# A change to a kernel

A Trainium2 kernel in raw Bass for eight cores. Each change is traced through the code before it is run; then its result is given, and at the end why.

## The inputs

From the reference program:

~~~python
kernel_name = 'mk_seq_preln_d1_jaxref_1024_ce47e1'
~~~

The reference program's inputs, by name, type and shape, before any split over the cores:

~~~text
L0_attn_x: float32 [16, 2048, 1024]
L0_attn_Wq: float32 [1024, 1024]
L0_attn_Wk: float32 [1024, 1024]
L0_attn_Wv: float32 [1024, 1024]
L0_attn_Wf1: float32 [1024, 128]
L0_attn_Wf2: float32 [128, 1024]
L0_attn_Wbeta: float32 [1024, 8]
L0_attn_Wog1: float32 [1024, 128]
L0_attn_Wog2: float32 [128, 1024]
L0_attn_norm_w: float32 [1024]
L0_attn_Wo: float32 [1024, 1024]
L0_ffn_w1: float32 [1024, 4096]
L0_ffn_b1: float32 [4096]
L0_ffn_w2: float32 [4096, 1024]
L0_ffn_b2: float32 [1024]
~~~

## The kernel

This version passes the check below. Parts that the changes do not touch are left out, as marked.

~~~python
import numpy as np
import ml_dtypes
from contextlib import ExitStack
import concourse.bass as bass
import concourse.mybir as mybir
from concourse.bass_utils import run_bass_kernel_spmd
F32 = mybir.dt.float32
BF16 = mybir.dt.bfloat16
AF = mybir.ActivationFunctionType
ALU = mybir.AluOpType
BF = ml_dtypes.bfloat16
AX = mybir.AxisListType.X
BATCH, NCORES, SEQ, D, H, HD = 16, 8, 2048, 1024, 8, 128
C, MACRO, FFN = 64, 256, 4096
SEQ_PER_CORE = BATCH // NCORES
NSUB, MACROS_PER_SEQ = MACRO // 128, SEQ // MACRO
NM = SEQ_PER_CORE * MACROS_PER_SEQ
EPS_LN, EPS_K, EPS_RMS = 1e-5, 1e-6, 1e-6
TOK = 128
NMA = SEQ // TOK
U = 32
WEIGHTS = [("Wq", [D, D]), ("Wk", [D, D]), ("Wv", [D, D]),
# ... lines 23 to 26 left out
def build_program():
    nc = bass.Bass("TRN2", target_bir_lowering=False)
    x_h = nc.dram_tensor("x", [SEQ_PER_CORE, SEQ, D], F32, kind="ExternalInput")
    wh = {nm: nc.dram_tensor(nm, shp, F32, kind="ExternalInput") for nm, shp in WEIGHTS}
    out_h = nc.dram_tensor("out", [SEQ_PER_CORE, SEQ, D], F32, kind="ExternalOutput")
    x2_dram = nc.dram_tensor("x2scratch", [SEQ_PER_CORE, SEQ, D], F32, kind="Internal")
    wbf = {nm: nc.dram_tensor(f"wbf_{nm}", [128, 8 * D], BF16, kind="Internal")
           for nm in ("Wq", "Wk", "Wv", "Wo")}
    for nm, shp in (("w1", [D, FFN]), ("w2", [FFN, D])):
        wbf[nm] = nc.dram_tensor(f"wbf_{nm}", shp, BF16, kind="Internal")
# ... lines 37 to 56 left out
    with ExitStack() as ctx:
        def sb(cx, name, shape, dt=F32):
            return cx.enter_context(nc.sbuf_tensor(name, shape, dt))
        def sem(name):
            return ctx.enter_context(nc.semaphore(name))
        PS = [ctx.enter_context(nc.psum_tensor(f"PB{i}", [128, 512], F32)) for i in range(8)]
        ident = sb(ctx, "ident", [128, 128], BF16)
        IDB = ident[:]
        def psb(i):
            return PS[i][:].bitcast(BF16)
        bank_full = [sem(f"bank_full{i}") for i in range(8)]
        bank_read = [sem(f"bank_read{i}") for i in range(8)]
        RING_D, RING_P, RING_C = (0, 1, 2), (3, 4), (5, 6, 7)
        USE, fills, turns = {}, [0] * 8, {}
        def next_bank(ring, *key):
            turn = turns.get(ring, 0)
            turns[ring] = turn + 1
            b = ring[turn % len(ring)]
            fills[b] += 1
            USE[key] = (b, fills[b])
            return b, fills[b]
# ... lines 78 to 82 left out
        d_wv, d_ffn, d_vh, d_x2 = sem("d_wv"), sem("d_ffn"), sem("d_vh"), sem("d_x2")
        a_ln, a_sq, a_lam, a_e, a_dc, a_rv = (sem(n) for n in (
            "a_ln", "a_sq", "a_lam", "a_e", "a_dc", "a_rv"))
        a_s0b, a_ysq, a_rms = (sem(n) for n in ("a_s0b", "a_ysq", "a_rms"))
        v_set, v_wo, v_ln, v_xn, v_cmp, v_lm, v_el, v_t16 = (sem(n) for n in (
            "v_set", "v_wo", "v_ln", "v_xn", "v_cmp", "v_lm", "v_el", "v_t16"))
        v_tr, v_sp, v_t21, v_x64, v_scan, v_c, v_hl = (sem(n) for n in (
            "v_tr", "v_sp", "v_t21", "v_x64", "v_scan", "v_c", "v_hl"))
        g_set, g_mul, g_dec, g_v, g_gate, g_t, g_z = (sem(n) for n in (
            "g_set", "g_mul", "g_dec", "g_v", "g_gate", "g_t", "g_z"))
        with ExitStack() as ca:
            WA = sb(ca, "WA", [128, 8 * D], BF16)
            WB = sb(ca, "WB", [128, 8 * D], BF16)
# ... lines 96 to 117 left out
            NE = 2
            E = [sb(ca, f"E{i}", [128, 8 * (C + 1)]) for i in range(NE)]
# ... lines 120 to 125 left out
            TT = sb(ca, "TT", [128, U * 128], BF16)
            Tn = sb(ca, "Tn", [128, U * 128], BF16)
            Vh = sb(ca, "Vh", [128, U * 128], BF16)
            gate = sb(ca, "gate", [128, 2048], BF16)
            gtmp = sb(ca, "gtmp", [128, 512])
            S0f = sb(ca, "S0f", [128, 16 * HD])
            S0b = sb(ca, "S0b", [128, 16 * HD], BF16)
# ... lines 133 to 137 left out
            R = sb(ca, "R", [128, 16 * 128], BF16)
            W = sb(ca, "W", [128, 16 * 128], BF16)
            RR = sb(ca, "RR", [128, MACRO], BF16)
            rst = sb(ca, "rst", [8, MACRO])
            cc = sb(ca, "cc", [128, 64])
            ceb = sb(ca, "ceb", [128, 32])
            tosteps = sb(ca, "tosteps", [128, 256])
            dcol = sb(ca, "dcol", [128, 64])
# ... lines 146 to 148 left out
            cmpT = gtmp[:].bitcast(BF16)
            def un(t, w):
                return t.rearrange("p (u w) -> p u w", w=w)
            M3, TT3, Tn3, Kt3, B3 = un(Mb, 128), un(TT[:], 128), un(Tn[:], 128), un(Kt[:], 128), un(Bt[:], 128)
# ... lines 153 to 155 left out
            def two_steps(t, lo, n):
                a = t[:]
                return bass.AP(a.tensor, a.offset + lo, [list(a.ap[0]), [C + 1, 8], [1, n], [1, 2]])
# ... lines 159 to 186 left out
            def pe_gate(e, m):
                ob, on = USE["fo", m]
                e.wait_ge(bank_read[ob], on)
                for hp in range(4):
                    b, n = next_bank(RING_D, "gt", m, hp)
                    if n > 1:
                        e.wait_ge(bank_read[b], n - 1)
                    for h2 in range(2):
                        h = 2 * hp + h2
                        t = e.matmul(PS[b][:, h2 * 256:(h2 + 1) * 256], Wog2[:, h * 128:(h + 1) * 128],
                                     foh[m % 2][:, 256:512], start=True, stop=True)
                    t.then_inc(bank_full[b], 1)
# ... lines 199 to 274 left out
            def pe_steps(e, m):
                b, n = next_bank(RING_D, "cs", m)
                e.wait_ge(bank_read[b], n - 1)
                e.wait_ge(v_c, 3 * (m + 1))
                for c in range(2):
                    t = e.matmul(PS[b][:, c * 16:(c + 1) * 16], tosteps[:, c * 128:(c + 1) * 128],
                                 ceb[:, 16:32], start=True, stop=True)
                t.then_inc(bank_full[b], 1)
            def pe_merge(e, m):
# ... lines 284 to 287 left out
                for nm, hp in order:
# ... lines 289 to 293 left out
                    elif nm == "U1":
                        zb, zn = USE["Z1", m, hp]
                        e.wait_ge(bank_read[zb], zn)
                        if hp == 0 and m:
                            e.wait_ge(g_z, m)
                        lhs, rhs = Tn, R
                    elif nm == "Z2":
                        e.wait_ge(v_x64, 4 * m + hp + 1)
                        lhs, rhs = Mb, X64
                    else:
                        zb, zn = USE["Z2", m, hp]
                        e.wait_ge(bank_read[zb], zn)
                        e.wait_ge(v_t21, 4 * m + hp + 1)
                        lhs, rhs = Tn, R
                    for i in range(8):
                        u = 8 * hp + i
                        t = e.matmul(PS[b][:, i * 64:(i + 1) * 64], lhs[:, u * 128:(u + 1) * 128],
                                     rhs[:, u * 64:(u + 1) * 64], start=True, stop=True)
                    t.then_inc(bank_full[b], 1)
            def pe_chain(e, m):
                if m == 0:
                    e.wait_ge(v_set, 3)
                for c in range(2):
                    for g in range(4):
                        b, n = next_bank(RING_C, "R", m, c, g)
                        if n > 1:
                            e.wait_ge(bank_read[b], n - 1)
                        if m or c:
                            e.wait_ge(a_s0b, 4 * (2 * m + c - 1) + g + 1)
                        for i in range(4):
                            a = 4 * g + i
                            u = 2 * a + c
                            t = e.matmul(PS[b][:, i * 128:(i + 1) * 128], Bt[:, u * 128:(u + 1) * 128],
                                         S0b[:, a * 128:(a + 1) * 128], start=True, stop=True)
                        t.then_inc(bank_full[b], 1)
                    for g in range(4):
                        b, n = next_bank(RING_C, "W", m, c, g)
                        e.wait_ge(bank_read[b], n - 1)
                        rb, rn = USE["R", m, c, g]
                        e.wait_ge(bank_read[rb], rn)
                        ub, un_ = USE["U2", m, g]
                        e.wait_ge(bank_read[ub], un_)
                        for i in range(4):
                            a = 4 * g + i
                            u = 2 * a + c
                            t = e.matmul(PS[b][:, i * 128:(i + 1) * 128], TT[:, u * 128:(u + 1) * 128],
                                         R[:, a * 128:(a + 1) * 128], start=True, stop=True)
                        t.then_inc(bank_full[b], 1)
                    for g in range(4):
                        b, n = next_bank(RING_C, "S", m, c, g)
                        e.wait_ge(bank_read[b], n - 1)
                        wb, wn = USE["W", m, c, g]
                        e.wait_ge(bank_read[wb], wn)
                        kb, kn = USE["Kt", m, g]
                        e.wait_ge(bank_read[kb], kn)
                        for i in range(4):
                            a = 4 * g + i
                            u = 2 * a + c
                            t = e.matmul(PS[b][:, i * 128:(i + 1) * 128], Ktm[:, u * 128:(u + 1) * 128],
                                         W[:, a * 128:(a + 1) * 128], start=True, stop=True)
                        t.then_inc(bank_full[b], 1)
                        if g % 2:
                            half = g // 2
                            b, n = next_bank(RING_C, "O", m, c, half)
                            e.wait_ge(bank_read[b], n - 1)
                            for hp in (2 * half, 2 * half + 1):
                                qb, qn = USE["Aq", m, hp]
                                e.wait_ge(bank_read[qb], qn)
                            for i in range(8):
                                a = 8 * half + i
                                u = 2 * a + c
                                e.matmul(PS[b][:, i * 64:(i + 1) * 64], S0b[:, a * 128:(a + 1) * 128],
                                         qd[:, u * 64:(u + 1) * 64], start=True, stop=False)
                                t = e.matmul(PS[b][:, i * 64:(i + 1) * 64], W[:, a * 128:(a + 1) * 128],
                                             Aq[:, u * 64:(u + 1) * 64], start=False, stop=True)
                            t.then_inc(bank_full[b], 1)
            def pe_lt(e, m):
                e.wait_ge(v_xn, 2 * (m + 1))
                for g in range(2):
                    b, n = next_bank(RING_D, "lt", m, g)
                    if n > 1:
                        e.wait_ge(bank_read[b], n - 1)
                    for i in range(8):
                        kk, s = 4 * g + i // 2, i % 2
                        t = e.transpose(psb(b)[:, i * 128:(i + 1) * 128],
                                        xn[:, s * D + kk * 128:s * D + (kk + 1) * 128], IDB)
                    t.then_inc(bank_full[b], 1)
            def pe_rs(e, m):
                b, n = next_bank(RING_D, "rs", m)
                e.wait_ge(bank_read[b], n - 1)
                for h in range(8):
                    e.wait_ge(a_ysq, 4 * m + h // 2 + 1)
                    t = e.matmul(PS[b][:, 0:MACRO], rowsum[:, 127 - h:255 - h],
                                 R[:, h * MACRO:(h + 1) * MACRO], start=(h == 0), stop=(h == 7))
                t.then_inc(bank_full[b], 1)
# ... lines 389 to 412 left out
            def pe_a(e):
                e.wait_ge(d_const, 16 * 6)
                e.wait_ge(v_set, 2)
                pe_lt(e, 0)
                for it in range(-1, NMA):
# ... lines 418 to 434 left out
            def dve_ln(e, m):
# ... lines 436 to 448 left out
                for s in range(2):
                    e.tensor_scalar(xn[:, s * D:(s + 1) * D], xs[:, s * D:(s + 1) * D],
                                    lncol[:, 24 + 2 * s:25 + 2 * s], lncol[:, 30 + s:31 + s],
                                    ALU.subtract, ALU.mult).then_inc(v_xn, 1)
            def dve_lt(e, m):
                for g in range(2):
                    b, n = USE["lt", m, g]
                    e.wait_ge(bank_full[b], n)
                    e.tensor_copy(lnT[:, g * 1024:(g + 1) * 1024], psb(b)).then_inc(bank_read[b], 1)
            def dve_M(e, m):
# ... lines 459 to 462 left out
                for i in range(8):
# ... lines 464 to 466 left out
                    cb = cc[:, 32 * (m % 2) + u:32 * (m % 2) + u + 4].unsqueeze(2).broadcast_to((128, 4, 128))
                    e.tensor_tensor(M3[:, u:u + 4, :], un(PS[b][:], 128), cb, ALU.mult).then_inc(bank_read[b], 1)
                mb = mask[:].unsqueeze(1).broadcast_to((128, 8, C))
                for hp in range(4):
                    b, n = USE["Aq", m, hp]
                    e.wait_ge(bank_full[b], n)
                    e.tensor_tensor(un(Aq[:, hp * 512:(hp + 1) * 512], C), un(PS[b][:], C), mb,
                                    ALU.mult).then_inc(bank_read[b], 1)
            def dve_lanes(e, m):
                for i in range(8):
# ... lines 477 to 486 left out
                for j in range(31):
# ... lines 488 to 491 left out
                    if j:
                        e.wait_ge(v_el, 62 * m + 2 * j)
                    e.tensor_tensor(t3, tj, lj, ALU.mult).then_inc(v_el, 1)
                    e.wait_ge(v_el, 62 * m + 2 * j + 1)
                    e.tensor_tensor(T3[:, 0:j + 1, j + 1:32], T3[:, 0:j + 1, j + 1:32], t3,
                                    ALU.add).then_inc(v_el, 1)
                e.wait_ge(v_el, 62 * (m + 1))
                e.tensor_copy(T16, Tl[:]).then_inc(v_t16, 1)
# ... lines 500 to 520 left out
            def dve_scan(e, m):
                for hp in range(4):
                    sl = slice(hp * 8 * (C + 1), (hp + 1) * 8 * (C + 1))
                    e.wait_ge(a_lam, 8 * m + 2 * hp + 2)
                    e.tensor_tensor_scan(lam[:, sl], keep[:], lam[:, sl], 0.0, ALU.mult,
                                         ALU.add).then_inc(v_scan, 1)
            def dve_c(e, m):
                b, n = USE["ss", m]
                eb, en = USE["be", m]
                e.wait_ge(bank_read[eb], en)
                e.tensor_scalar(ceb[:, 0:16], ceb[:, 0:16], 1.0, None, ALU.add).then_inc(v_c, 1)
                e.wait_ge(v_c, 3 * m + 1)
                e.wait_ge(bank_full[b], n)
                e.wait_ge(a_rv, 2 * m + 2)
                if m:
                    cb, cn = USE["cs", m - 1]
                    e.wait_ge(bank_full[cb], cn)
                e.scalar_tensor_tensor(ceb[:, 16:32], PS[b][:, 0:16], EPS_K, ceb[:, 0:16],
                                       ALU.add, ALU.mult).then_inc(bank_read[b], 1)
                e.wait_ge(bank_read[b], n)
                e.reciprocal(ceb[:, 16:32], ceb[:, 16:32]).then_inc(v_c, 1)
                e.wait_ge(v_c, 3 * m + 2)
                e.tensor_scalar(ceb[:, 16:32], ceb[:, 16:32], -2.0, None, ALU.mult).then_inc(v_c, 1)
            def dve_steps(e, m):
                b, n = USE["cs", m]
                e.wait_ge(bank_full[b], n)
                e.tensor_copy(cc[:, 32 * (m % 2):32 * (m % 2) + 32].rearrange("p (h s c) -> p c s h", h=8, s=2),
                              PS[b][:, 0:32].rearrange("p (c s h) -> p c s h", c=2, s=2)).then_inc(bank_read[b], 1)
            def dve_merge(e, m):
                for hp in range(4):
                    us = slice(8 * hp, 8 * hp + 8)
                    b, n = USE["U1", m, hp]
                    p3 = un(PS[b][:], 64)
                    e.wait_ge(bank_full[b], n)
                    e.tensor_copy(TT3[0:32, us, 32:64], p3[0:32, :, 0:32])
                    e.tensor_copy(TT3[64:96, us, 96:128], p3[64:96, :, 32:64]).then_inc(bank_read[b], 1)
                    e.wait_ge(bank_read[b], n)
                    if m:
                        zb, zn = USE["Z2", m - 1, hp]
                        e.wait_ge(bank_full[zb], zn)
                    e.tensor_copy(X64_3[64:128, us, :], TT3[64:128, us, 64:128]).then_inc(v_x64, 1)
                    e.transpose(Tn3[32:64, us, 0:32], TT3[0:32, us, 32:64]).then_inc(v_t21, 1)
            def dve_chain(e, m):
                p = 32 * (m % 2)
                for c in range(2):
                    for g in range(4):
                        b, n = USE["R", m, c, g]
                        e.wait_ge(bank_full[b], n)
                        if c == 0:
                            e.wait_ge(d_vh, 64 * (m + 1))
                            zb, zn = USE["U2", m, g]
                            e.wait_ge(bank_full[zb], zn)
                        else:
                            zb, zn = USE["W", m, 0, g]
                            e.wait_ge(bank_full[zb], zn)
                        for i in range(4):
                            a = 4 * g + i
                            u = 2 * a + c
                            h, s = a // 2, a % 2
                            vo = ((2 * s + c) * 8 + h) * 128
                            t = e.scalar_tensor_tensor(R[:, a * 128:(a + 1) * 128],
                                                       PS[b][:, i * 128:(i + 1) * 128],
                                                       cc[:, p + u:p + u + 1], Vh[:, vo:vo + 128],
                                                       ALU.mult, ALU.add)
                        t.then_inc(bank_read[b], 1)
                    for g in range(4):
                        b, n = USE["S", m, c, g]
                        e.wait_ge(bank_full[b], n)
                        e.wait_ge(g_dec, 4 * (2 * m + c) + g + 1)
                        for i in range(4):
                            a = 4 * g + i
                            u = 2 * a + c
                            t = e.scalar_tensor_tensor(S0f[:, a * 128:(a + 1) * 128],
                                                       PS[b][:, i * 128:(i + 1) * 128],
                                                       dcol[:, p + u:p + u + 1],
                                                       S0f[:, a * 128:(a + 1) * 128], ALU.mult, ALU.add)
                        t.then_inc(bank_read[b], 1)
                        if g % 2:
                            half = g // 2
                            b, n = USE["O", m, c, half]
                            e.wait_ge(bank_full[b], n)
                            if c == 0 and half == 0:
                                e.wait_ge(g_gate, 4 * (m + 1))
                                if m:
                                    ob, on = USE["wo", m - 1, 3]
                                    e.wait_ge(bank_full[ob], on)
                                if m + 1 < NMA:
                                    sb_, sn = USE["ss", m + 1]
                                    e.wait_ge(bank_full[sb_], sn)
                            ya = y[:].rearrange("p (a c t) -> p a c t", c=2, t=C)[:, 8 * half:8 * half + 8, c, :]
                            ga = gate[:].rearrange("p (a c t) -> p a c t", c=2, t=C)[:, 8 * half:8 * half + 8, c, :]
                            e.tensor_tensor(ya, un(PS[b][:], C), ga, ALU.mult).then_inc(bank_read[b], 1)
            def dve_hl(e, m):
                e.wait_ge(a_rms, 2 * (m + 1))
                if m:
                    b, n = USE["bc", m - 1, 3]
                    e.wait_ge(bank_full[b], n)
                else:
                    e.wait_ge(g_set, 5)
                e.tensor_copy(RR[0:8, :], rst[:]).then_inc(v_hl, 1)
                e.wait_ge(v_hl, 2 * m + 1)
                e.tensor_tensor(RR[32:40, :], rst[:], RR[0:8, :], ALU.subtract).then_inc(v_hl, 1)
            def dve_out(e, m):
                for hp in range(4):
# ... lines 625 to 627 left out
                    yh = y[:, hp * 512:(hp + 1) * 512]
                    e.tensor_tensor(yh, PS[b][:], yh, ALU.mult).then_inc(bank_read[b], 1)
                e.wait_ge(d_xr, 32 * (m + 1))
                for i in range(4):
                    b, n = USE["wo", m, i]
                    e.wait_ge(bank_full[b], n)
                    xr = Mx[:, i * 512:(i + 1) * 512]
                    e.tensor_tensor(xr, PS[b][:], xr, ALU.add).then_inc(bank_read[b], 1)
            def dve_a(e):
                for i, val in enumerate((EPS_LN, EPS_K, EPS_RMS, 1.0)):
                    t = e.memset(epsc[:, i:i + 1], val)
                t.then_inc(v_set, 1)
                e.memset(onescol[:], 1.0).then_inc(v_set, 1)
                dve_ln(e, 0)
                dve_lt(e, 0)
                e.wait_ge(d_nw, 16)
                for kp in range(4):
                    e.wait_ge(d_stage[kp % 2], 16 * (kp // 2 + 1))
                    for k2 in range(2):
                        kk = 2 * kp + k2
                        t = e.tensor_scalar((Ktm if kk < 4 else Bt)[:, (kk % 4) * D:(kk % 4 + 1) * D],
                                            (S0f if kp % 2 == 0 else Mx)[:, k2 * D:(k2 + 1) * D],
                                            nw[:, kk:kk + 1], None, ALU.mult)
                    t.then_inc(v_wo, 1)
                e.wait_ge(v_wo, 4)
                e.memset(S0f[:], 0.0)
                e.memset(S0b[:], 0.0).then_inc(v_set, 1)
                for it in range(-1, NMA):
                    if it >= 0:
# ... lines 657 to 676 left out
            def act_ln(e, m):
                e.wait_ge(v_ln, 6 * (m + 1))
                e.activation(lncol[:, 28:30], lncol[:, 25:29:2], AF.Ln, bias=epsc[:, 0:1]).then_inc(a_ln, 1)
                e.wait_ge(a_ln, 2 * m + 1)
                if m:
                    e.wait_ge(v_xn, 2 * m)
                e.activation(lncol[:, 30:32], lncol[:, 28:30], AF.Exp, scale=-0.5).then_inc(a_ln, 1)
            def act_Kt(e, m):
                for hp in range(4):
                    b, n = USE["Kt", m, hp]
                    e.wait_ge(bank_full[b], n)
                    if m:
                        sb_, sn = USE["S", m - 1, 1, hp]
                        e.wait_ge(bank_full[sb_], sn)
                    elif hp == 0:
                        e.wait_ge(d_wos, 32)
                    e.copy(Ktm[:, hp * 1024:(hp + 1) * 1024], psb(b)).then_inc(bank_read[b], 1)
            def act_gate(e, m):
                for hp in range(4):
                    b, n = USE["gt", m, hp]
                    e.wait_ge(bank_full[b], n)
                    if m or hp:
                        e.wait_ge(g_gate, 4 * m + hp)
                    if m and hp == 0:
                        e.wait_ge(v_sp, m)
                    e.activation(gtmp[:], PS[b][:], AF.Tanh, scale=0.5).then_inc(bank_read[b], 1)
            def act_dense(e, m):
                for hp in range(4):
# ... lines 705 to 722 left out
                e.wait_ge(bank_full[b], n)
                e.copy(foh[m % 2][:], PS[b][:]).then_inc(bank_read[b], 1)
                for i in range(4):
                    b, n = USE["v", m, i]
                    e.wait_ge(bank_full[b], n)
                    if m and i == 0:
                        e.wait_ge(d_vh, 64 * m)
                    e.activation(v[:, i * 512:(i + 1) * 512], PS[b][:], AF.Silu).then_inc(bank_read[b], 1)
            def act_f(e, m):
                b, n = USE["be", m]
                e.wait_ge(bank_full[b], n)
                if m:
                    e.wait_ge(v_c, 3 * m)
                e.activation(ceb[:, 0:16], PS[b][:, 0:16], AF.Exp, scale=-1.0).then_inc(bank_read[b], 1)
                for hp in range(4):
                    b, n = USE["f2", m, hp]
# ... lines 739 to 741 left out
                    l3 = lam3[:, 8 * hp:8 * hp + 8, 1:C + 1]
                    e.activation(l3, un(PS[b][:], C), AF.Exp, scale=-1.0).then_inc(bank_read[b], 1)
                    e.wait_ge(bank_read[b], n)
                    e.activation(l3, l3, AF.Ln, bias=epsc[:, 3:4]).then_inc(a_lam, 2)
# ... lines 746 to 751 left out
                e.wait_ge(a_rv, 2 * m + 1)
                e.activation(rv[:, p:p + 16], rv[:, p:p + 16], AF.Exp, scale=-0.5).then_inc(a_rv, 1)
            def act_e(e, m, idx):
                hp, n = idx % 4, 8 * m + idx
                e.wait_ge(v_scan, 4 * m + hp + 1)
                if n >= NE:
                    j = n - NE
                    e.wait_ge(g_mul, 12 * (j // 8) + ((j % 8 + 1) if j % 8 < 4 else 6 + 2 * (j % 8 - 4)))
                e.activation(E[n % NE][:], lam[:, hp * 520:(hp + 1) * 520], AF.Exp,
                             scale=1.0 if idx < 4 else -1.0).then_inc(a_e, 1)
            def act_dc(e, m):
                e.wait_ge(v_scan, 4 * (m + 1))
                if m >= 2:
                    b, n = USE["S", m - 2, 1, 3]
                    e.wait_ge(bank_read[b], n)
                e.activation(dcol[:, 32 * (m % 2):32 * (m % 2) + 32].unsqueeze(2), lam3[:, :, C:C + 1], AF.Exp,
                             scale=-1.0).then_inc(a_dc, 1)
            def act_merge(e, m):
                order = (("Z1", 0), ("Z1", 1), ("Z1", 2), ("Z1", 3), ("Z2", 0), ("Z2", 1), ("U2", 0),
                         ("Z2", 2), ("U2", 1), ("Z2", 3), ("U2", 2), ("U2", 3))
                for nm, hp in order:
                    b, n = USE[nm, m, hp]
                    e.wait_ge(bank_full[b], n)
                    if nm == "U2":
                        e.copy(TT3[0:64, 8 * hp:8 * hp + 8, 64:128],
                               un(PS[b][:], 64)[0:64, :, :]).then_inc(bank_read[b], 1)
                    else:
                        if nm == "Z1" and hp == 0 and m:
                            rb, rn = USE["rs", m - 1]
                            e.wait_ge(bank_full[rb], rn)
                        if nm == "Z2":
                            ub, un_ = USE["U1", m, hp]
                            e.wait_ge(bank_full[ub], un_)
                        e.copy(R[:, hp * 512:(hp + 1) * 512], PS[b][:]).then_inc(bank_read[b], 1)
            def act_W(e, m, c, g):
                b, n = USE["W", m, c, g]
                e.wait_ge(bank_full[b], n)
                if m or c:
                    pm, pc = (m, 0) if c else (m - 1, 1)
                    for key in (("S", pm, pc, g), ("O", pm, pc, g // 2)):
                        rb, rn = USE[key]
                        e.wait_ge(bank_full[rb], rn)
                e.copy(W[:, g * 512:(g + 1) * 512], PS[b][:]).then_inc(bank_read[b], 1)
            def act_S(e, m, c, g):
                b, n = USE["S", m, c, g]
                e.wait_ge(bank_read[b], n)
                ob, on = USE["O", m, c, g // 2]
                e.wait_ge(bank_full[ob], on)
                e.copy(S0b[:, g * 512:(g + 1) * 512], S0f[:, g * 512:(g + 1) * 512]).then_inc(a_s0b, 1)
            def act_chain(e, m):
                nxt = m + 1 < NMA
                for c in range(2):
                    for g in range(4):
                        act_W(e, m, c, g)
                    if nxt:
                        act_e(e, m + 1, 2 + 2 * c)
                    for g in range(4):
                        act_S(e, m, c, g)
                    if nxt:
                        act_e(e, m + 1, 3 + 2 * c)
            def act_rms(e, m):
                for hp in range(4):
                    for key in (("O", m, 1, hp // 2), ("O", m, 0, hp // 2)):
                        b, n = USE[key]
                        e.wait_ge(bank_read[b], n)
                    wb, wn = USE["W", m, 1, 3]
                    e.wait_ge(bank_full[wb], wn)
                    e.activation(R[:, hp * 512:(hp + 1) * 512], y[:, hp * 512:(hp + 1) * 512],
                                 AF.Square).then_inc(a_ysq, 1)
                b, n = USE["rs", m]
                e.wait_ge(bank_full[b], n)
                if m:
                    e.wait_ge(v_hl, 2 * m)
                e.activation(rst[:], PS[b][0:8, 0:MACRO], AF.Ln, scale=1.0 / HD,
                             bias=epsc[0:8, 2:3]).then_inc(bank_read[b], 1)
                e.wait_ge(bank_read[b], n)
                e.activation(rst[:], rst[:], AF.Exp, scale=-0.5).then_inc(a_rms, 2)
            def act_a(e):
                e.wait_ge(v_set, 1)
                act_ln(e, 0)
                for it in range(-1, NMA):
                    nxt = it + 1 < NMA
                    if it >= 0:
                        act_Kt(e, it)
                        act_gate(e, it)
                    if nxt:
                        act_dense(e, it + 1)
                        act_f(e, it + 1)
                    if it >= 0:
                        act_merge(e, it)
                    if nxt:
                        act_dc(e, it + 1)
                        act_e(e, it + 1, 0)
                        act_e(e, it + 1, 1)
                    if it >= 0:
                        act_chain(e, it)
                    elif nxt:
                        for idx in range(2, 6):
                            act_e(e, it + 1, idx)
                    if it + 2 < NMA:
                        act_ln(e, it + 2)
                    if it >= 0:
                        act_rms(e, it)
                    if nxt:
                        act_e(e, it + 1, 6)
                        act_e(e, it + 1, 7)
            def pool_mul(e, m, idx):
                hp, n = idx % 4, 8 * m + idx
                ks = k[:, hp * 512:(hp + 1) * 512].rearrange("p (u t) -> p u t", t=C)
                k2 = ks.unsqueeze(3).broadcast_to((128, 8, C, 2))
                us = slice(hp * 1024, (hp + 1) * 1024)
                e.wait_ge(a_e, n + 1)
                if idx < 4:
                    b, w = USE["k", m, hp]
                    e.wait_ge(bank_read[b], w)
                    if m:
                        b, w = USE["Aq", m - 1, hp]
                        e.wait_ge(bank_full[b], w)
                    dst, cnt = Kt, 1
                else:
                    if m:
                        b, w = USE["R", m - 1, 1, hp]
                        e.wait_ge(bank_full[b], w)
                    elif idx == 4:
                        e.wait_ge(d_wos, 32)
                    dst = Bt
                d4 = dst[:, us].rearrange("p (u t s) -> p u t s", t=C, s=2)
                e.tensor_tensor(d4, k2, two_steps(E[n % NE], 0, C), ALU.mult).then_inc(g_mul, 1)
                if idx >= 4:
                    b, w = USE["q", m, hp]
                    e.wait_ge(bank_read[b], w)
                    if m:
                        b, w = USE["O", m - 1, 1, hp // 2]
                        e.wait_ge(bank_full[b], w)
                    e.tensor_tensor(un(qd[:, hp * 512:(hp + 1) * 512], C), un(q[:, hp * 512:(hp + 1) * 512], C),
                                    un(E[n % NE][:], C + 1)[:, :, 1:C + 1], ALU.mult).then_inc(g_mul, 1)
            def pool_dec(e, m, c):
                p = 32 * (m % 2)
                e.wait_ge(a_dc, m + 1)
                if m == 0 and c == 0:
                    e.wait_ge(v_set, 3)
                for g in range(4):
                    if m or c:
                        pm, pc = (m, 0) if c else (m - 1, 1)
                        e.wait_ge(a_s0b, 4 * (2 * pm + pc) + g + 1)
                    d4 = dcol[:, p + 8 * g + c:p + 8 * g + 8:2].unsqueeze(2).broadcast_to((128, 4, 128))
                    s3 = S3[:, 4 * g:4 * g + 4, :]
                    e.tensor_tensor(s3, s3, d4, ALU.mult).then_inc(g_dec, 1)
            def pool_v(e, m):
                p = 16 * (m % 2)
                e.wait_ge(a_rv, 2 * m + 2)
                for s in range(2):
                    for j in range(2):
                        b, n = USE["v", m, 2 * s + j]
                        e.wait_ge(bank_read[b], n)
                    v3 = un(v[:, s * D:(s + 1) * D], 128)
                    e.tensor_tensor(v3, v3, rv[:, p + 8 * s:p + 8 * s + 8].unsqueeze(2).broadcast_to((128, 8, 128)),
                                    ALU.mult).then_inc(g_v, 1)
            def pool_gate(e, m):
                for hp in range(4):
                    b, n = USE["gt", m, hp]
                    e.wait_ge(bank_read[b], n)
                    if m:
                        ob, on = USE["O", m - 1, 1, hp // 2]
                        e.wait_ge(bank_read[ob], on)
                    e.tensor_scalar(gate[:, hp * 512:(hp + 1) * 512], gtmp[:], 0.5, 0.5, ALU.mult,
                                    ALU.add).then_inc(g_gate, 1)
            def pool_lane_init(e, m):
                if m:
                    e.wait_ge(v_t16, m)
                e.memset(Tl[:], 0.0).then_inc(g_t, 1)
                e.wait_ge(g_t, 2 * m + 1)
                e.memset(Tl[:, 0:1024:33], 1.0).then_inc(g_t, 1)
            def pool_clear(e, m):
                if m:
                    b, n = USE["U2", m - 1, 3]
                    e.wait_ge(bank_full[b], n)
                    e.wait_ge(g_gate, 4 * (m + 1))
                    e.memset(Tn3[32:64, :, 0:32], 0.0).then_inc(g_z, 1)
                    e.wait_ge(g_z, m)
            def pool_a(e):
                for dst, nm in ((WA, "Wq"), (WB, "Wk")):
                    e.dma_start(dst[:].rearrange("p (k j) -> p k j", k=8),
                                wh[nm].ap().rearrange("(k p) j -> p k j", p=128)
                                ).then_inc(d_wq0 if nm == "Wq" else d_wk0, 16)
                for dst, nm, w in ((Wf1, "Wf1", HD), (Wog1, "Wog1", HD), (Wbe, "Wbeta", H)):
                    e.dma_start(dst[:].rearrange("p (k j) -> p k j", k=8),
                                wh[nm].ap().rearrange("(k p) j -> p k j", p=128)).then_inc(d_small, 16)
                for dst, nm in ((Wf2, "Wf2"), (Wog2, "Wog2")):
                    e.dma_start(dst[:], wh[nm].ap()).then_inc(d_small, 16)
                e.dma_start(wbf["Wv"].ap().rearrange("p (k j) -> p k j", k=8),
                            wh["Wv"].ap().rearrange("(k p) j -> p k j", p=128)).then_inc(d_wv, 16)
                e.memset(lam3[:, :, 0:1], 0.0).then_inc(g_set, 1)
                for t in (TT, Tn, X32, X64):
                    z = e.memset(t[:], 0.0)
                e.memset(RR[:], 0.0)
                e.memset(Vh[:], 0.0).then_inc(g_set, 4)
                for i, nm in enumerate(("w1", "w2")):
                    if i:
                        e.wait_ge(d_ffn, 16)
                    e.dma_start(wbf[nm].ap(), wh[nm].ap()).then_inc(d_ffn, 16)
                pool_lane_init(e, 0)
                for it in range(-1, NMA):
                    nxt = it + 1 < NMA
                    if it >= 0:
                        pool_gate(e, it)
                        pool_clear(e, it)
                    if nxt:
                        pool_v(e, it + 1)
                    if it >= 0:
                        pool_dec(e, it, 0)
                    if nxt:
                        pool_mul(e, it + 1, 0)
                        pool_mul(e, it + 1, 1)
                    if it >= 0:
                        pool_dec(e, it, 1)
                    if nxt:
                        for idx in range(2, 8):
                            pool_mul(e, it + 1, idx)
                    if it >= 0 and nxt:
                        pool_lane_init(e, it + 1)
            def tok_rows(h, m, s):
                return h.ap()[s, m * TOK:(m + 1) * TOK, :]
            def sp_x(e, m):
                if m:
                    e.wait_ge(v_xn, 2 * m)
                e.dma_start(xs[:].rearrange("p (s d) -> p s d", s=2),
                            x_h.ap()[:, m * TOK:(m + 1) * TOK, :].rearrange("s t d -> t s d")).then_inc(d_x, 16)
            def sp_wv(e, m):
                b, n = USE["q", m, 3]
                e.wait_ge(bank_full[b], n)
                if m == 0:
                    e.wait_ge(d_wqs, 16)
                    e.wait_ge(d_wv, 16)
                e.dma_start(WA[:], wbf["Wv"].ap()).then_inc(d_wa, 16)
            def sp_vh(e, m):
                e.wait_ge(g_v, 2 * (m + 1))
                if m:
                    b, n = USE["R", m - 1, 1, 3]
                    e.wait_ge(bank_read[b], n)
                else:
                    e.wait_ge(g_set, 5)
                for s in range(2):
                    for c in range(2):
                        e.dma_start(Vh[1::2, (2 * s + c) * 1024:(2 * s + c + 1) * 1024],
                                    v[c * C:(c + 1) * C, s * D:(s + 1) * D]).then_inc(d_vh, 16)
            def sync_a(e):
                sp_x(e, 0)
                for dst, src in ((ident, c_ident), (mask, c_mask), (rowsum, c_rowsum),
                                 (rowpick, c_rowpick), (keep, c_keep), (tosteps, c_tosteps)):
                    e.dma_start(dst[:], src.ap()).then_inc(d_const, 16)
                e.dma_start(nw[:], wh["norm_w"].ap().rearrange("(k p) -> p k", p=128),
                            allow_slow_non_contiguous=True).then_inc(d_nw, 16)
                for kp in range(4):
                    if kp >= 2:
                        e.wait_ge(v_wo, kp - 1)
                    e.dma_start((S0f if kp % 2 == 0 else Mx)[:].rearrange("p (k j) -> p k j", k=2),
                                wh["Wo"].ap()[kp * 256:(kp + 1) * 256, :].rearrange("(k p) j -> p k j", p=128)
                                ).then_inc(d_stage[kp % 2], 16)
                sp_x(e, 1)
                e.wait_ge(d_wq0, 16)
                e.dma_start(wbf["Wq"].ap(), WA[:]).then_inc(d_wqs, 16)
                e.wait_ge(v_wo, 4)
                e.dma_start(wbf["Wo"].ap()[:, 0:4 * D], Ktm[:]).then_inc(d_wos, 16)
# ... lines 1016 to 1019 left out
                for it in range(-1, NMA):
                    nxt = it + 1 < NMA
                    if nxt:
                        if it >= 0:
                            sp_wv(e, it + 1)
                    if it >= 0 and nxt:
                        b, n = USE["k", it + 1, 3]
                        e.wait_ge(bank_full[b], n)
# ... lines 1028 to 1035 left out
                    if it >= 0:
# ... lines 1037 to 1039 left out
                        for s in range(2):
                            e.dma_start(Mx[:, s * D:(s + 1) * D], tok_rows(x_h, it, s)).then_inc(d_xr, 16)
                    if nxt:
                        sp_vh(e, it + 1)
                    if it >= 0 and it + 3 < NMA:
# ... lines 1045 to 1062 left out
        with ExitStack() as cb:
# ... lines 1064 to 1084 left out
            RB = 0
            def act_ln(e, m, base, x_sb, yT, xsem, xval, ycnt):
                for sub in range(NSUB):
# ... lines 1088 to 1096 left out
                    e.wait_ge(a_lnb, 3 * r + 2)
                    e.activation(lncol[:, 7:8], lncol[:, 6:7], AF.Exp, scale=-0.5).then_inc(a_lnb, 1)
            def dve_ln(e, base, x_sb, yT, xsem, xval, rows=NSUB):
                for sub in range(rows):
# ... lines 1101 to 1110 left out
                    e.tensor_tensor(lncol[:, 4:5], lncol[:, 1:2], lncol[:, 1:2],
                                    ALU.mult).then_inc(v_lnb, 1)
                    e.wait_ge(v_lnb, 6 * r + 4)
                    e.tensor_tensor(lncol[:, 5:6], lncol[:, 3:4], lncol[:, 4:5],
                                    ALU.subtract).then_inc(v_lnb, 1)
                    e.wait_ge(a_lnb, 3 * r + 3)
                    e.tensor_scalar(yT[:, sub * D:(sub + 1) * D], xs, lncol[:, 1:2],
                                    lncol[:, 7:8], ALU.subtract, ALU.mult).then_inc(v_lnb, 1)
            def sp_xb(e, m):
                if m >= NM:
                    return
                s, t0 = m % SEQ_PER_CORE, (m // SEQ_PER_CORE) * MACRO
                if m >= 2:
                    e.wait_ge(u_y, 8 * (m - 1))
                    e.wait_ge(v_lnb, 6 * (RB + 2 * (m - 1)))
                for sub in range(NSUB):
                    e.dma_start(xP[m % 2][:, sub * D:(sub + 1) * D],
                                x2_dram.ap()[s, t0 + sub * 128:t0 + (sub + 1) * 128, :]
                                ).then_inc(e_x[m % 2], 16)
# ... lines 1130 to 1175 left out
            def dve_ltb(e, m):
                for grp in range(2):
                    e.wait_ge(q_lt, 2 * m + grp + 1)
                    for i in range(8):
                        kk, sub = grp * 4 + i % 4, i // 4
                        t = e.tensor_copy(lnTP[m % 2][:, kk * MACRO + sub * 128:
                                                      kk * MACRO + (sub + 1) * 128],
                                          psb(7)[:, i * 128:(i + 1) * 128])
                    t.then_inc(u_lt, 1)
            def dve_b(e):
# ... lines 1186 to 1194 left out
                for m in range(NM):
# ... lines 1196 to 1198 left out
                    for sub in range(NSUB):
                        for j in range(2):
# ... lines 1201 to 1207 left out
                            e.tensor_tensor(y_sb[:, c0:c0 + 512], PS[4 + 2 * sub + j][:],
                                            b2bc[:, j * 512:(j + 1) * 512], ALU.add).then_inc(u_y, 1)
                            e.wait_ge(u_y, 2 * i + 1)
                            e.tensor_tensor(y_sb[:, c0:c0 + 512], y_sb[:, c0:c0 + 512],
                                            xP[m % 2][:, c0:c0 + 512], ALU.add).then_inc(u_y, 1)
                    if m + 1 < NM:
                        dve_ltb(e, m + 1)
# ... lines 1215 to 1227 left out
            def pe_b(e):
# ... lines 1229 to 1233 left out
                for j in range(2):
                    e.matmul(PS[1 + j][:], onesrow[:], wstage[0:1, j * 512:(j + 1) * 512],
                             start=True, stop=True).then_inc(q_b, 1)
                pe_ltb(e, 0)
                e.wait_ge(u_b, 3)
# ... lines 1239 to 1276 left out
def _in_maps(x, weights):
    maps = []
    for c in range(NCORES):
        m = {"x": np.ascontiguousarray(x[c * SEQ_PER_CORE:(c + 1) * SEQ_PER_CORE])}
        m.update(weights)
        maps.append(m)
    return maps
# ... lines 1284 to 1302 left out
~~~

## The check

Each version is built for the chip and then run in the instruction-level simulator with its race detector on. The run must end, and the outputs must be finite and agree with the reference within bounds. A version can fail by a data race, a semaphore race, a deadlock, NaN or inf, wrong values, a read of memory that it has not written, or a refusal by the build. The simulator fills memory that was never written with NaN and refuses most reads of bytes that still belong to an earlier tile.

## Change 1, to the kernel above

~~~diff
--- before.py
+++ after.py
@@ -326,6 +326,8 @@
                             t = e.matmul(PS[b][:, i * 128:(i + 1) * 128], Bt[:, u * 128:(u + 1) * 128],
                                          S0b[:, a * 128:(a + 1) * 128], start=True, stop=True)
                         t.then_inc(bank_full[b], 1)
+                    if c == 0:
+                        e.wait_ge(d_vh, 64 * (m + 1))
                     for g in range(4):
                         b, n = next_bank(RING_C, "W", m, c, g)
                         e.wait_ge(bank_read[b], n - 1)
@@ -336,8 +338,11 @@
                         for i in range(4):
                             a = 4 * g + i
                             u = 2 * a + c
+                            vo = ((2 * (a % 2) + c) * 8 + a // 2) * 128
+                            e.matmul(PS[b][:, i * 128:(i + 1) * 128], TT[:, u * 128:(u + 1) * 128],
+                                     Vh[:, vo:vo + 128], start=True, stop=False)
                             t = e.matmul(PS[b][:, i * 128:(i + 1) * 128], TT[:, u * 128:(u + 1) * 128],
-                                         R[:, a * 128:(a + 1) * 128], start=True, stop=True)
+                                         R[:, a * 128:(a + 1) * 128], start=False, stop=True)
                         t.then_inc(bank_full[b], 1)
                     for g in range(4):
                         b, n = next_bank(RING_C, "S", m, c, g)
@@ -567,34 +572,21 @@
                         b, n = USE["R", m, c, g]
                         e.wait_ge(bank_full[b], n)
                         if c == 0:
-                            e.wait_ge(d_vh, 64 * (m + 1))
                             zb, zn = USE["U2", m, g]
                             e.wait_ge(bank_full[zb], zn)
                         else:
                             zb, zn = USE["W", m, 0, g]
                             e.wait_ge(bank_full[zb], zn)
-                        for i in range(4):
-                            a = 4 * g + i
-                            u = 2 * a + c
-                            h, s = a // 2, a % 2
-                            vo = ((2 * s + c) * 8 + h) * 128
-                            t = e.scalar_tensor_tensor(R[:, a * 128:(a + 1) * 128],
-                                                       PS[b][:, i * 128:(i + 1) * 128],
-                                                       cc[:, p + u:p + u + 1], Vh[:, vo:vo + 128],
-                                                       ALU.mult, ALU.add)
-                        t.then_inc(bank_read[b], 1)
+                        cb = cc[:, p + 8 * g + c:p + 8 * g + 8:2].unsqueeze(2).broadcast_to((128, 4, 128))
+                        e.tensor_tensor(un(R[:, g * 512:(g + 1) * 512], 128), un(PS[b][:], 128), cb,
+                                        ALU.mult).then_inc(bank_read[b], 1)
                     for g in range(4):
                         b, n = USE["S", m, c, g]
                         e.wait_ge(bank_full[b], n)
-                        e.wait_ge(g_dec, 4 * (2 * m + c) + g + 1)
-                        for i in range(4):
-                            a = 4 * g + i
-                            u = 2 * a + c
-                            t = e.scalar_tensor_tensor(S0f[:, a * 128:(a + 1) * 128],
-                                                       PS[b][:, i * 128:(i + 1) * 128],
-                                                       dcol[:, p + u:p + u + 1],
-                                                       S0f[:, a * 128:(a + 1) * 128], ALU.mult, ALU.add)
-                        t.then_inc(bank_read[b], 1)
+                        if m or c:
+                            e.wait_ge(g_dec, 4 * (2 * m + c - 1) + g + 1)
+                        ss = S0f[:, g * 512:(g + 1) * 512]
+                        e.tensor_tensor(ss, PS[b][:], ss, ALU.add).then_inc(bank_read[b], 1)
                         if g % 2:
                             half = g // 2
                             b, n = USE["O", m, c, half]
@@ -797,7 +789,14 @@
                 e.wait_ge(bank_read[b], n)
                 ob, on = USE["O", m, c, g // 2]
                 e.wait_ge(bank_full[ob], on)
-                e.copy(S0b[:, g * 512:(g + 1) * 512], S0f[:, g * 512:(g + 1) * 512]).then_inc(a_s0b, 1)
+                if c == 0 and g == 0:
+                    e.wait_ge(a_dc, m + 1)
+                for i in range(4):
+                    a = 4 * g + i
+                    d = 32 * (m % 2) + 2 * a + c
+                    t = e.activation(S0b[:, a * 128:(a + 1) * 128], S0f[:, a * 128:(a + 1) * 128],
+                                     AF.Copy, scale=dcol[:, d:d + 1])
+                t.then_inc(a_s0b, 1)
             def act_chain(e, m):
                 nxt = m + 1 < NMA
                 for c in range(2):
@@ -888,12 +887,8 @@
             def pool_dec(e, m, c):
                 p = 32 * (m % 2)
                 e.wait_ge(a_dc, m + 1)
-                if m == 0 and c == 0:
-                    e.wait_ge(v_set, 3)
                 for g in range(4):
-                    if m or c:
-                        pm, pc = (m, 0) if c else (m - 1, 1)
-                        e.wait_ge(a_s0b, 4 * (2 * pm + pc) + g + 1)
+                    e.wait_ge(a_s0b, 4 * (2 * m + c) + g + 1)
                     d4 = dcol[:, p + 8 * g + c:p + 8 * g + 8:2].unsqueeze(2).broadcast_to((128, 4, 128))
                     s3 = S3[:, 4 * g:4 * g + 4, :]
                     e.tensor_tensor(s3, s3, d4, ALU.mult).then_inc(g_dec, 1)
@@ -958,15 +953,18 @@
                         pool_clear(e, it)
                     if nxt:
                         pool_v(e, it + 1)
-                    if it >= 0:
-                        pool_dec(e, it, 0)
                     if nxt:
                         pool_mul(e, it + 1, 0)
                         pool_mul(e, it + 1, 1)
                     if it >= 0:
+                        pool_dec(e, it, 0)
+                    if nxt:
+                        for idx in range(2, 6):
+                            pool_mul(e, it + 1, idx)
+                    if it >= 0 and nxt:
                         pool_dec(e, it, 1)
                     if nxt:
-                        for idx in range(2, 8):
+                        for idx in range(6, 8):
                             pool_mul(e, it + 1, idx)
                     if it >= 0 and nxt:
                         pool_lane_init(e, it + 1)
~~~

### Trace

1. The hunks in order:
   - `pe_chain`, W phase: new `e.wait_ge(d_vh, 64 * (m + 1))` at c == 0.
   - `pe_chain`, W matmuls: a second matmul with rhs `Vh[:, vo:vo + 128]`, start=True/stop=False, before the R matmul (False/True). Ring C banks 5 to 7.
   - `dve_chain`, R phase: the `d_vh` wait and the `Vh` operand go; one `tensor_tensor` of PSUM by a broadcast of `cc` writes R.
   - `dve_chain`, S phase: the decay is dropped, `S0f += PS[b]`, and the `g_dec` wait is one chunk lower, guarded by `m or c`.
   - `act_S`: four activations scaled by `dcol`, with an `a_dc` wait.
   - `pool_dec`: waits `a_s0b` of its own chunk; the `v_set` wait goes.
   - `pool_a`: `pool_dec(it, 0)` moves after mul 0 and 1; `pool_dec(it, 1)` after mul 2 to 5, only if `nxt`.

2. Index check of the R hunk. For g=0, c=0 the slice p:p+8:2 gives 0, 2, 4, 6; the old u=2a+c for a=0..3 gives the same. For g=3, c=1 it is p+25, 27, 29, 31, and u for a=12..15 is 25..31. R columns g*512 onward hold a=4g..4g+3. One PSUM input and one SBUF input, so legal on VectorE. The indices agree.

3. Index check of the W hunk. vo = ((2*(a%2)+c)*8 + a//2)*128 equals the old expression with s=a%2, h=a//2. The largest is a=15, c=1: (3*8+7)*128 = 3968, ending at 4096, the width of Vh. The product TT·Vh + TT·R equals TT·(Vh+R). The algebra holds.

4. Does start=True on column block i=1 spoil block i=0? The Trainium skill (PSUM) says a first matmul clears the written-bits of the whole bank × quadrant, not the data. Block 0's pair is finished before block 1 starts, and no later matmul adds to block 0. The accumulation is sound.

5. State algebra. Old: Pool made S0f·d, then DVE added PS·d. New: S0f + PS on DVE; ACT writes S0b = (S0f+PS)·d; Pool then multiplies S0f by the same d from `dcol` column p+8g+c+2i. `act_S` uses d = 32*(m%2)+2a+c, the same column. After both, S0f equals the old value. For m=0, c=0 there is no decay pending and S0f is the zero from DVE's own memset, so no `g_dec` wait is needed.

6. S0f ordering. DVE S(m,c,g) bumps `bank_read`; `act_S` waits it; Pool waits `a_s0b` 4*(2m+c)+g+1, which comes on the fourth activation; the next DVE S waits `g_dec` at that same number. For m=0, c=1, g=0 DVE waits 1, and `pool_dec(0,0)` g=0 makes it 1. For m=1, c=0, g=3 it waits 8, and `pool_dec(0,1)` makes 5..8. The last chunk's decay is skipped at m=15, and nothing waits for it. The chain is closed.

7. Does the Pool reordering deadlock? Before `pool_dec(m,0)` come mul 0 and 1 of m+1, needing act_e 0 and 1, issued by ACT ahead of `act_chain`. act_e 2, ahead of `act_S(m,0)`, needs mul 0, which is before the dec. Mul 2 and 3 follow act_e 2 and 3. Mul 4 needs act_e 4 (after `act_W(m,1)`), R(m,1,0) full and O(m,1,0) full. PE reaches those with DVE S(m,1,g) needing only `g_dec` from `pool_dec(m,0)`, already issued. Mul 5 needs act_e 5, after `act_S(m,1)`, which depends on nothing later on Pool. Then `pool_dec(m,1)` has its `a_s0b`. No cycle appears.

8. dcol reuse. `act_dc(m)` overwrites the half that `pool_dec(m-2,1)` and `act_S(m-2)` read. For the second, `pool_dec(m-2,1)` itself waits for the last `a_s0b` of `act_S(m-2)`, so what covers that Pool work covers both. For Pool, `act_gate(m-1)` waits `g_gate` 4(m-1)+hp, so at hp=1 an increment from `pool_gate(m-1)`, which follows `pool_dec(m-2,1)` on Pool's queue, and precedes `act_dc(m)` on ACT. Each core takes its share of Pool instructions in order, so the later completion covers the earlier one. Closed by that line.

9. Vh arrival. Removed from DVE: `d_vh` 64(m+1). PE now waits the same value before its first W of m; Pool's memset of Vh comes before the first DMAs through `g_set` 5. The DMA count per m is 4×16 = 64. The read after write is ordered.

10. Vh reuse, the other direction. Who holds the next write until the reads are over? `sp_vh(m)` writes `Vh[1::2, ...]` after `g_v` 2(m+1) and `b, n = USE["R", m - 1, 1, 3]` / `e.wait_ge(bank_read[b], n)`. That `bank_read` was raised by the DVE instruction that read Vh. In the new code the DVE instruction for R no longer reads Vh; the reader is PE's W matmul, and `sp_vh` has no wait on W.

11. By numbers for it=0: `sp_vh(1)` is released by `bank_read` of R(0,1,3). PE's W(0,1,3) waits `rb, rn = USE["R", 0, 1, 3]`, the very same value, so it can begin only once the DMA's wait is already met. W(0,1,3) reads Vh for a=12..15, c=1: vo = (8+6)*128=1792, (24+6)*128=3840, 1920 and 3968. The DMA with s=0, c=1 writes columns 1024..2047, and s=1, c=1 writes 3072..4095, on odd partitions; PE reads all 128 partitions. The bytes overlap.

12. Could `g_v` order it? `pool_v(1)` waits `a_rv` 4 and the `bank_read` of v(1), both from the dense part, and stands before `pool_dec(0,0)` on Pool, as it did before the change. It says nothing about W(0,1,·). Lines 1028 to 1035 and 1037 to 1039 of `sync_a` are left out, so a later wait in them cannot be excluded; what is printed between them, the `Mx` loads and the `USE["k", it + 1, 3]` wait, does not name W.

13. Remaining point: R writes at c=1 still wait for W(m,0,g) full, and R at c=0 for U2, so R is protected. `act_W` and the O phase are unaltered.

14. Forecast: steps 2 to 9 close; step 11 leaves PE's read of Vh in W(m,1,g) and the DMA of `sp_vh(m+1)` unordered, both released by one `bank_read`. The race detector would report this on Vh at the first turnover, it=0, ahead of any wrong value. The hidden lines of `sync_a` are the only reserve.

Verdict before the run: it fails with a data race (chance of passing: 6 in 100).

### Result

The version failed with a data race.

~~~text
RaceCondition: Single-core race (core 0)
WRITE(Vh) without proper synchronization with prior op READ(Vh) which is PE instruction #813, but this WRITE is only synchronized with PE instructions through #812. The current op is SDMA packets on HWDGE queue of SP (qSPDynamicHW) engines 0,1,2,3,4,5,6,7,8,9,10,11,12,13,14,15 (#30 on engine 0).
Prior Instruction I-1020 :  PE Matmult out=[dt.float32@PB7_set:[[512, 128], [1, 128]]] in=[dt.bfloat16@Vh_set+1024:[[4096, 128], [1, 128]], dt.bfloat16@TT_set+128:[[4096, 128], [1, 128]]] start_tensor_calc=True stop_tensor_calc=False tile_size=(128, 128) tile_position=(0, 0) 
Current Instruction I-25197 :  SP DMACopy out=[dt.bfloat16@Vh_set+5120:[[8192, 64], [1, 1024]]] in=[dt.bfloat16@v_set+131072:[[2048, 64], [1, 1024]]] queue=qSPDynamicHW mode=Copy oob_is_err=True cce_op=AluOpType.bypass single_packet=False ant_dge_precooked=False  update:S[d_vh]+=16
~~~

## Trying a fix

Steps 10, 11 and 14 found it. PE #813, reading `Vh` at 1024 into PB7, opens W(0,1,0); #812 ends R(0,1,3). The SP write at 5120 is partition 1, column 1024, of `sp_vh(1)`. That DMA needs `bank_full` of W(m-1,1,3), PE's last `Vh` reader.

~~~diff
--- before.py
+++ after.py
@@ -986,6 +986,6 @@
                 e.wait_ge(g_v, 2 * (m + 1))
                 if m:
-                    b, n = USE["R", m - 1, 1, 3]
-                    e.wait_ge(bank_read[b], n)
+                    b, n = USE["W", m - 1, 1, 3]
+                    e.wait_ge(bank_full[b], n)
                 else:
                     e.wait_ge(g_set, 5)
~~~

W(m-1,1,3) completes after every PE read of the old `Vh`, and PE waits for the R copies before it, so the former ordering is kept too. No printed wait on that W leads back to the new DMA, and the `USE` key comes from the same `pe_chain` call as the R key. The main remaining risk is a fault that this race hid: the moved Pool decays, the `dcol` halves, or a left-out line that leans on DVE's dropped `d_vh` wait. Chance of passing: 88 in 100.

The patched version passed the check.

The run confirms the missing wait: the patched version passes, though it was not run on a chip. The patch cures the fault and keeps every other hunk. It gives up the overlap of all four `Vh` copies with W(m-1,1,·), though the c=0 copies were already ordered by the old R wait; splitting the wait by c is another mend. That the message shows m=0 is likely, not printed. The hunks were not tested alone.

## Why change 1 failed

The rule that decides, from the code and the message, is that a DMA may rewrite a buffer that an engine reads only after its last reader's completion or something ordered after it. Before the change, the DVE instructions that raised R's `bank_read` read `Vh` themselves, so that count also covered the reads. The Trainium skill (TensorE) says matmuls complete in program order, so the last W matmul's `bank_full` covers all earlier `Vh` reads. Without it a chip could be harmed: nothing holds the DMA back while PE still reads.

The trace in hindsight. Steps 10 and 11 decided it. Step 14 says that both sides are released by one `bank_read` for W(m,1,g), which is too wide: W(m,1,0) waits for the `bank_read` of R(m,1,0), not of R(m,1,3), yet it is just as unordered against the DMA. The trace worked through W(0,1,3); the message catches a W(m,1,0), in the family named in step 14. Step 12 misplaces two printed pieces: the `USE["k", it + 1, 3]` wait stands before both left-out ranges and the `Mx` loads after both, not between them. The other numbers recount, among them 1792, 3840, 1920 and 3968 in step 11 and 5..8 in step 6. Step 12's reserve is settled by the failing run: no left-out wait covered W at the reported DMA. The patched version passes with the other hunks kept, so no cycle (step 7) or wrong value (steps 2 to 6) appeared in the simulator. "First turnover, it=0" stays likely.

To carry over. When a change moves a buffer's read to another engine or a later instruction, find every writer that reuses the buffer and check that its wait is met only after the new last reader has completed, either by that completion or by something ordered after it; the old reader's completion alone does not show this.
